# A change to a kernel

A Trainium2 kernel in raw Bass. Each change is traced through the code before it is run; then its result is given, and at the end why.

## The inputs

The reference program's inputs, by name, type and shape:

~~~text
x: float32 [4, 512, 256]
ctx_1024: float32 [4, 1601, 256]
mask_S2_ik0: int32 [1601]
L0_xattn_qkv_w: float32 [768, 256]
L0_xattn_proj_w: float32 [256, 256]
L0_xattn_proj_b: float32 [256]
L0_ffn_ln1_g: float32 [256]
L0_ffn_ln1_b: float32 [256]
L0_ffn_w_qkv: float32 [256, 768]
L0_ffn_b_qkv: float32 [768]
L0_ffn_w_o: float32 [256, 256]
L0_ffn_b_o: float32 [256]
L0_ffn_ln2_g: float32 [256]
L0_ffn_ln2_b: float32 [256]
L0_ffn_gate_w: float32 [256, 8]
L0_ffn_gate_b: float32 [8]
L0_ffn_W1: float32 [8, 256, 1024]
L0_ffn_b1: float32 [8, 1024]
L0_ffn_W2: float32 [8, 1024, 256]
L0_ffn_b2: float32 [8, 256]
~~~

## The kernel

This version passes the check below. Parts that the changes do not touch are left out, as marked.

~~~python
from contextlib import ExitStack
import numpy as np
import concourse.bass as bass
from concourse import mybir
P = 128
F32 = mybir.dt.float32
F32R = mybir.dt.float32r
I32 = mybir.dt.int32
U32 = mybir.dt.uint32
ALU = mybir.AluOpType
ACT = mybir.ActivationFunctionType
AX = mybir.AxisListType.X
PASSES = ((1, 0), (0, 1), (0, 0))
def xattn_moe_kernel(nc, x, ctx_in, mask, qkv_w, proj_w, proj_b, ln1_g, ln1_b, w_qkv, b_qkv, w_o, b_o,
                     ln2_g, ln2_b, gate_w, gate_b, W1, b1, W2, b2, out):
    B, S, D = x.shape
    M = ctx_in.shape[1]
    E, _, DFF = W1.shape
    DC = D // P
    NT = S // P
    MT = -(-M // P)
    ML = M - (MT - 1) * P
    MG = -(-M // 512)
    H = 16
    DK = D // H
    HG = H // 4
    FT = DFF // P
    NB = B * NT
    XSCALE = float(D // 8) ** -0.5
    SSCALE = float(DK) ** -0.5
    EPS = 1e-5
    def mrows(t):
        return P if t < MT - 1 else ML
    def mcols(g):
        return min(512, M - 512 * g)
    def bcast_rows(v, n):
        return v.rearrange("(a n) -> a n", a=1).to_broadcast([P, n])
    with ExitStack() as keep:
        def sb(name, shape, dt=F32, stack=keep):
            return stack.enter_context(nc.sbuf_tensor(name, shape, dt))
        PS = keep.enter_context(nc.psum_tensor("banks", [P, 8, 512], F32))
        def bank(i):
            return PS[:, i, :]
# ... lines 44 to 48 left out
        Wqkv_s = sb("w_qkv_s", [P, 2, DC, 3 * D], F32R)
# ... lines 50 to 58 left out
        bqk_col = sb("bqk_col", [P, 2 * DC])
        mask01 = sb("mask01", [P, MT])
        pile = sb("pile", [P, 2, 2, 4, P], F32R)
        ones_at = sb("ones_at", [P, 1])
        b1_col = sb("b1_col", [P, E * FT])
        tri = sb("before", [P, P])
# ... lines 65 to 67 left out
        x1_rows = nc.dram_tensor("x1_rows", (NB * P, D), F32).ap()
        x2_rows = nc.dram_tensor("x2_rows", (NB * P, D), F32).ap()
        BT = 2 * P
        BODY = 8
        NBLK = -(-(2 * NB * P // BT + E - 1) // BODY) * BODY
        sorted_in = nc.dram_tensor("sorted_in", ((NBLK + 2) * BT, D), F32).ap()
        sorted_out = nc.dram_tensor("sorted_out", (NBLK * BT, D), F32).ap()
        zeroed = keep.enter_context(nc.semaphore("zeroed"))
        ZR = (NBLK + 2) * BT // P
        ZC = ZR // 4
        def clear(sems):
            for s in sems:
                nc.sync.sem_clear(s)
            nc.all_engine_barrier()
        def semaphores(stack, names):
            made = {n: stack.enter_context(nc.semaphore(n)) for n in names.split()}
            return made, list(made.values())
        def chain(eng, sem):
            count = [0]
            def step(ins):
                count[0] += 1
                ins.then_inc(sem, 1)
                eng.wait_ge(sem, count[0])
            return step
        def product(pe, out_ap, lhsT, rhs, k_chunks, first=True, last=True):
            n = 0
            for k in range(k_chunks):
                for a, b in PASSES:
                    ins = pe.matmul(out_ap, lhsT(a, k), rhs(b, k), start=first and n == 0,
                                    stop=last and n == 3 * k_chunks - 1)
                    n += 1
            return ins
# ... lines 100 to 210 left out
        with ExitStack() as bs:
# ... lines 212 to 229 left out
            def inverse_root(pool, stats_ready, rstd_ready, n):
                pool.wait_ge(stats_ready, n)
                pool.tensor_tensor(rstd[:, :], veps[:, :], halves[:, 0:NT], ALU.pow).then_inc(rstd_ready, 1)
            with nc.Fori(0, B) as b:
                with ExitStack() as st:
# ... lines 235 to 256 left out
                    with nc.Block() as block:
                        @block.sync
                        def _(sp):
                            sp.dma_start(xq[:, :, :], xb.rearrange("(t p) d -> p t d", p=P)).then_inc(s["xq_in"], 16)
                            sp.dma_start(cn[:, 0:MT - 1, :], cb[0:(MT - 1) * P, :].rearrange("(t p) d -> p t d", p=P))\
                                .then_inc(s["ctx_in"], 16)
                            sp.dma_start(cn[0:ML, MT - 1, :], cb[(MT - 1) * P:M, :]).then_inc(s["ctx_in"], 16)
                            sp.dma_start(xr[:, :, :].rearrange("p (c r) d -> p c r d", r=2),
                                         xb.rearrange("(c p r) d -> p c r d", p=P, r=2)).then_inc(s["xr_in"], 16)
                            sp.wait_ge(s["xr_in"], 16)
                        @block.gpsimd
                        def _(pool):
                            inverse_root(pool, s["stats"], s["inv"], 1)
                            pool.wait_ge(s["ctx_in"], 32)
                            for t in range(MT):
                                m = mrows(t)
                                pool.tensor_scalar(cm[0:m, 0, t, :], cn[0:m, t, :], mask01[0:m, t:t + 1], None,
                                                   ALU.mult).then_inc(s["cm_hi"], 1)
                            pool.wait_ge(s["xr_in"], 16)
                            for t in range(NT):
                                pool.tensor_tensor(xr[:, t, :], xr[:, t, :], pb_row[:, :], ALU.add).then_inc(s["xr_ready"], 1)
                        @block.tensor
                        def _(pe):
# ... lines 280 to 301 left out
                            def scores(t):
                                if t:
                                    pe.wait_ge(s["p_ready"], t)
                                for g in range(MG):
                                    w = mcols(g) + mcols(g) % 2
                                    ins = product(pe, PS[:, g, 0:w], lambda a, k: qT[:, a, k, t * P:(t + 1) * P],
                                                  lambda a, k: cT[:, a, k, g * 512:g * 512 + w], DC)
                                ins.then_inc(s["s_ps"], 1)
                            def turn_probs(t):
                                pe.wait_ge(s["p_ready"], t + 1)
                                for g in range(MG):
                                    n = t * MG + g
                                    if n >= 2:
                                        pe.wait_ge(s["pT_lo"], n - 1)
                                    for i in range(4 * g, min(4 * g + 4, MT)):
                                        m = mrows(i)
                                        o = (i - 4 * g) * P
                                        ins = pe.transpose(PS[0:m, 4 + n % 2, o:o + P], pr[:, i * P:i * P + m],
                                                           ident[:, :])
                                    ins.then_inc(s["pT_ps"], 1)
# ... lines 322 to 348 left out
                            for r in range(2):
                                pe.wait_ge(s["t_lo"], r + 1)
                                for c in range(DC):
                                    product(pe, PS[:, 2 * r + c, 0:D],
                                            lambda a, k: WvT_s[:, a, k, c * P:(c + 1) * P],
                                            lambda a, k: tT[:, a, r, k * D:(k + 1) * D], DC).then_inc(s["y_ps"], 1)
                        @block.scalar
                        def _(act):
                            def round_off(src, dst, ready, n, done):
                                act.wait_ge(ready, n)
                                act.activation(dst, src, ACT.Copy).then_inc(done, 1)
                            for n, (g, c) in enumerate(groups):
                                w = mcols(g)
# ... lines 362 to 366 left out
                            def exp(t):
                                act.wait_ge(s["s_max"], t + 1)
                                if t:
                                    act.wait_ge(s["pT_ps"], MG * t)
                                act.activation(pr[:, :], PS[:, 0:MG, :].rearrange("p g n -> p (g n)")[:, 0:M],
                                               ACT.Exp, bias=nb[:, t:t + 1], scale=XSCALE,
                                               accum_out=rs[:, t:t + 1]).then_inc(s["p_ready"], 1)
                            exp(0)
                            for t in range(NT):
# ... lines 376 to 388 left out
                                act.activation(ac[:, 0, t, :], PS[:, 6 + t % 2, 0:D], ACT.Copy,
                                               scale=ri[:, t:t + 1]).then_inc(s["ac_hi"], 1)
                            for r in range(2):
                                round_off(bank(4 + r), tT[:, 0, r, :], s["t_ps"], r + 1, s["t_hi"])
                        @block.vector
                        def _(dve):
# ... lines 395 to 398 left out
                            dve.engine_nop().then_inc(s["xn_ready"], 1)
                            def remainder(src, hi, lo, ready, n, done):
                                dve.wait_ge(ready, n)
                                dve.tensor_tensor(lo, src, hi.bitcast(F32), ALU.subtract).then_inc(done, 1)
                            for n, (g, c) in enumerate(groups):
                                w = mcols(g)
# ... lines 405 to 411 left out
                            def row_max(t):
                                dve.wait_ge(s["s_ps"], t + 1)
                                own(dve.tensor_reduce(mx[:, t:t + 1],
                                                      PS[:, 0:MG, :].rearrange("p g n -> p (g n)")[:, 0:M], AX, ALU.max))
                                dve.tensor_scalar(nb[:, t:t + 1], mx[:, t:t + 1], -XSCALE, None, ALU.mult)\
                                    .then_inc(s["s_max"], 1)
                            row_max(0)
                            for t in range(MT):
# ... lines 420 to 425 left out
                            for t in range(NT):
                                for g in range(MG):
# ... lines 428 to 430 left out
                                    remainder(PS[0:m, 4 + n % 2, 0:k * P],
                                              pT[0:m, 0, 4 * g:4 * g + k, :].rearrange("p t n -> p (t n)"),
                                              pT[0:m, 1, 4 * g:4 * g + k, :].rearrange("p t n -> p (t n)"),
                                              s["pT_hi"], n + 1, s["pT_lo"])
                                dve.wait_ge(s["p_ready"], t + 1)
                                dve.reciprocal(ri[:, t:t + 1], rs[:, t:t + 1]).then_inc(s["ac_inv"], 1)
                                if t + 1 < NT:
                                    row_max(t + 1)
                                dve.wait_ge(s["ac_hi"], t + 1)
                                dve.scalar_tensor_tensor(out=ac[:, 1, t, :], in0=PS[:, 6 + t % 2, 0:D],
                                                         scalar=ri[:, t:t + 1], in1=ac[:, 0, t, :].bitcast(F32),
                                                         op0=ALU.mult, op1=ALU.subtract).then_inc(s["ac_lo"], 1)
                            for r in range(2):
                                remainder(bank(4 + r), tT[:, 0, r, :],
# ... lines 445 to 452 left out
                with ExitStack() as st:
# ... lines 454 to 463 left out
                    PG = 4
                    pe_ring = 6
                    pb = sb("s_probs", [P, pe_ring, 4, S], stack=st)
                    oT = sb("s_out_t", [P, HG, S], stack=st)
                    rec = sb("s_inv", [P, NT, H], stack=st)
                    on = sb("s_out", [P, NT, D], stack=st)
                    x2 = sb("x2", [P, NT, D], stack=st)
                    oS = hT
                    s, every = semaphores(st, "stats inv hn_ready own hT_ps h32_ready hT_hi hT_lo qk_ps qk_hi qk_lo v_ps v_ready "
                                              "pile_ps q_piled k_piled s_ps s_max m_ps m_hi m_lo m_rows st_ps p_ready pv_done o_ps "
                                              "oT_ready on_ps on_ready oS_ps oS_hi oS_lo x2_ps x2_ready h0_ready h0b stored")
                    LAG = 26
                    UNITS = H * NT
                    def s_unit(i):
                        return i // NT, i % NT
                    def t_unit(j):
                        return j // (4 * NT), (j // 4) % NT, j % 4
                    with nc.Block() as block:
                        @block.sync
                        def _(sp):
                            sp.dma_start(x1_rows[bass.ds(b * S, S), :].rearrange("(t p) d -> p t d", p=P), x1[:, :, :])\
                                .then_inc(s["stored"], 16)
                            for g in range(HG):
                                sp.wait_ge(s["m_lo"], g + 1)
                                for h in range(4):
                                    row = 64 * (h % 2) + 3 * DK
                                    sp.dma_start(Qs[row:row + 2, (4 * g + h) // 2, :].bitcast(F32),
                                                 m2[h:h + 1, g, :, :].bitcast(F32))\
                                        .then_inc(s["m_rows"], 16)
                            for t in range(NT):
                                sp.wait_ge(s["x2_ready"], t + 1)
# ... lines 495 to 497 left out
                        def _(pool):
                            inverse_root(pool, s["stats"], s["inv"], 1)
                            pool.memset(va[:, :, :, DK:32], 1.0)
                            inverse_root(pool, s["stats"], s["inv"], 2)
                            pool.wait_ge(s["h0_ready"], 1)
                            for t in range(NT):
                                pool.tensor_tensor(h0[:, t, :], h0[:, t, :], bo_row[:, :], ALU.add).then_inc(s["h0b"], 1)
                        @block.tensor
                        def _(pe):
                            def turn(src, b0, done):
                                for c in range(DC):
                                    for t in range(NT):
                                        ins = pe.transpose(PS[:, b0 + c, t * P:(t + 1) * P],
                                                           src[:, t, c * P:(c + 1) * P], ident[:, :])
                                    ins.then_inc(done, 1)
                            pe.wait_ge(s["hn_ready"], 1)
                            turn(hn, 0, s["hT_ps"])
                            pe.wait_ge(s["hT_lo"], DC)
                            for n in range(2 * DC):
                                product(pe, bank(2 + n), lambda a, k: Wqkv_s[:, a, k, n * P:(n + 1) * P],
                                        lambda a, k: hT[:, a, k, :], DC).then_inc(s["qk_ps"], 1)
                            for t in range(NT):
                                product(pe, PS[:, (6, 7, 0, 1)[t], 0:D], lambda a, k: hT[:, a, k, t * P:(t + 1) * P],
                                        lambda a, k: Wqkv_s[:, a, k, 2 * D:3 * D], DC).then_inc(s["v_ps"], 1)
                            pe.wait_ge(s["qk_lo"], 2 * DC)
                            for n in range(H):
                                at, q_or_k = n // 2, n % 2
                                if n >= 4:
                                    pe.wait_ge(s[("q_piled", "k_piled")[q_or_k]], at - 1)
                                for part in range(2):
                                    ins = pe.matmul(bank(2 + n % 4), pile[:, q_or_k, part, at % 4, :],
                                                    qk[:, part, q_or_k * DC + at // 4, :], start=part == 0, stop=part == 1)
                                ins.then_inc(s["pile_ps"], 1)
                            pe.wait_ge(s["v_ready"], NT)
                            pe.wait_ge(s["q_piled"], H // 2)
                            pe.wait_ge(s["k_piled"], H // 2)
                            def pv(u):
                                g, kt = u // NT, u % NT
                                pe.wait_ge(s["p_ready"], 4 * u + 4)
                                if kt == 0 and g:
                                    pe.wait_ge(s["oT_ready"], g)
                                for h in range(4):
                                    ins = pe.matmul(PS[32 * h:32 * h + 32, 6, :], va[:, kt, 4 * g + h, :],
                                                    pb[:, u % pe_ring, h, :], start=kt == 0, stop=kt == NT - 1)
                                ins.then_inc(s["pv_done"], 1)
                            for i in range(UNITS + LAG + 8):
                                if i < UNITS:
                                    h, qt = s_unit(i)
                                    r = 64 * (h % 2)
                                    if i >= 3:
                                        pe.wait_ge(s["s_max"], i - 2)
                                    pe.matmul(bank(i % 3), Qs[r:r + 3 * DK, h // 2, qt * P:(qt + 1) * P],
                                              Ks[r:r + 3 * DK, h // 2, :], start=True, stop=True).then_inc(s["s_ps"], 1)
                                if i % 16 == 2 and 1 <= i // 16 <= HG:
                                    g = i // 16 - 1
                                    pe.wait_ge(s["s_max"], 16 * (g + 1))
                                    if g:
                                        pe.wait_ge(s["m_lo"], g)
                                    for qt in range(NT):
                                        ins = pe.transpose(PS[0:4, 7, qt * P:(qt + 1) * P], mx[:, qt, 4 * g:4 * g + 4],
                                                           ident[:, :])
                                    ins.then_inc(s["m_ps"], 1)
                                j = i - LAG
                                if 0 <= j < UNITS:
                                    g, kt, hh = t_unit(j)
                                    h = 4 * g + hh
                                    r = 64 * (h % 2)
                                    if j % 16 == 0:
                                        pe.wait_ge(s["m_rows"], 64 * (g + 1))
                                    if j >= 3:
                                        pe.wait_ge(s["p_ready"], j - 2)
                                    pe.matmul(bank(3 + j % 3), Ks[r:r + 3 * DK + 2, h // 2, kt * P:(kt + 1) * P],
                                              Qs[r:r + 3 * DK + 2, h // 2, :], start=True, stop=True).then_inc(s["st_ps"], 1)
                                u = (j - 6) // 4
                                if j >= 6 and (j - 6) % 4 == 0 and u < UNITS // 4 and u % PG == PG - 1:
                                    for n in range(u - PG + 1, u + 1):
                                        pv(n)
                            pe.wait_ge(s["oT_ready"], HG)
                            for t in range(NT):
                                for g in range(HG):
# ... lines 578 to 582 left out
                            for t in range(NT):
                                product(pe, PS[:, t, 0:D], lambda a, k: oS[:, a, k, t * P:(t + 1) * P],
                                        lambda a, k: Wo_s[:, a, k, :], DC).then_inc(s["x2_ps"], 1)
                        @block.scalar
                        def _(act):
                            for c in range(DC):
                                act.wait_ge(s["hT_ps"], c + 1)
                                act.activation(h32[:, c, :], bank(c), ACT.Identity, bias=cols[:, 1, c:c + 1],
                                               scale=cols[:, 0, c:c + 1]).then_inc(s["h32_ready"], 1)
                                act.wait_ge(s["h32_ready"], c + 1)
                                act.activation(hT[:, 0, c, :], h32[:, c, :], ACT.Copy).then_inc(s["hT_hi"], 1)
                            for n in range(2 * DC):
                                act.wait_ge(s["qk_ps"], n + 1)
                                act.activation(qk[:, 0, n, :], bank(2 + n), ACT.Identity, bias=bqk_col[:, n:n + 1])\
                                    .then_inc(s["qk_hi"], 1)
                            for n in range(1, H, 2):
                                act.wait_ge(s["pile_ps"], n + 1)
                                act.activation(Ks[:, n // 2, :], bank(2 + n % 4), ACT.Identity, bias=ones_at[:, 0:1])\
                                    .then_inc(s["k_piled"], 1)
                            def keep_o(g):
                                act.wait_ge(s["pv_done"], NT * (g + 1))
                                act.activation(oT[:, g, :], bank(6), ACT.Copy).then_inc(s["oT_ready"], 1)
                            def round_max(g):
                                act.wait_ge(s["m_ps"], g + 1)
                                act.activation(m2[:, g, 0, :], PS[0:4, 7, :], ACT.Copy, scale=-1.0).then_inc(s["m_hi"], 1)
                            round_max(0)
                            for j in range(UNITS):
                                if j % 16 == 10 and j // 16 + 1 < HG:
                                    round_max(j // 16 + 1)
                                u = j // 4
                                if j % 4 == 0 and u >= pe_ring:
                                    act.wait_ge(s["pv_done"], u - pe_ring + 1)
                                act.wait_ge(s["st_ps"], j + 1)
                                act.activation(pb[:, u % pe_ring, j % 4, :], bank(3 + j % 3), ACT.Exp, scale=SSCALE)\
                                    .then_inc(s["p_ready"], 1)
                                if j % 16 == 4 and j > 16:
                                    keep_o(j // 16 - 1)
                            keep_o(HG - 1)
                            for c in range(DC):
                                act.wait_ge(s["oS_ps"], c + 1)
                                act.activation(oS[:, 0, c, :], bank(4 + c), ACT.Copy).then_inc(s["oS_hi"], 1)
                        @block.vector
                        def _(dve):
# ... lines 626 to 630 left out
                            def h_lo(n, c):
                                dve.wait_ge(s["hT_hi"], n)
                                dve.tensor_tensor(hT[:, 1, c, :], h32[:, c, :], hT[:, 0, c, :].bitcast(F32), ALU.subtract)\
                                    .then_inc(s["hT_lo"], 1)
                            for c in range(DC):
                                h_lo(c + 1, c)
                            for n in range(2 * DC):
                                dve.wait_ge(s["qk_hi"], n + 1)
                                dve.scalar_tensor_tensor(out=qk[:, 1, n, :], in0=bank(2 + n), scalar=bqk_col[:, n:n + 1],
                                                         in1=qk[:, 0, n, :].bitcast(F32), op0=ALU.add,
                                                         op1=ALU.subtract).then_inc(s["qk_lo"], 1)
                            for t in range(NT):
                                dve.wait_ge(s["v_ps"], t + 1)
                                dve.tensor_tensor(va[:, t, :, 0:DK],
                                                  PS[:, (6, 7, 0, 1)[t], 0:D].rearrange("p (h d) -> p h d", h=H),
                                                  bv_row[:, :].rearrange("p (h d) -> p h d", h=H), ALU.add)\
                                    .then_inc(s["v_ready"], 1)
                            for n in range(0, H, 2):
                                dve.wait_ge(s["pile_ps"], n + 1)
                                dve.tensor_copy(Qs[:, n // 2, :], bank(2 + n % 4)).then_inc(s["q_piled"], 1)
                            def max_lo(g):
                                dve.wait_ge(s["m_hi"], g + 1)
                                dve.scalar_tensor_tensor(out=m2[:, g, 1, :], in0=PS[0:4, 7, :], scalar=-1.0,
                                                         in1=m2[:, g, 0, :].bitcast(F32), op0=ALU.mult,
                                                         op1=ALU.subtract).then_inc(s["m_lo"], 1)
                            for i in range(UNITS):
                                h, qt = s_unit(i)
                                dve.wait_ge(s["s_ps"], i + 1)
                                dve.tensor_reduce(mx[:, qt, h:h + 1], bank(i % 3), AX, ALU.max).then_inc(s["s_max"], 1)
                                if i % 16 == 4 and i > 16:
                                    max_lo(i // 16 - 1)
                            max_lo(HG - 1)
                            for t in range(NT):
                                o = PS[:, t, :].rearrange("p (h d) -> p h d", d=32)
                                dve.wait_ge(s["on_ps"], t + 1)
                                own(dve.reciprocal(rec[:, t, :], o[:, :, DK]))
                                dve.tensor_tensor(on[:, t, :].rearrange("p (h d) -> p h d", h=H), o[:, :, 0:DK],
                                                  rec[:, t, :].unsqueeze(2).to_broadcast([P, H, DK]), ALU.mult)\
# ... lines 669 to 674 left out
                            for t in range(NT):
                                dve.wait_ge(s["x2_ps"], t + 1)
                                dve.tensor_tensor(x2[:, t, :], PS[:, t, 0:D], h0[:, t, :], ALU.add).then_inc(s["x2_ready"], 1)
                    clear(every)
        with ExitStack() as est:
# ... lines 680 to 683 left out
            TT = BT // P
            PIECE = DC * DFF // 4
            def expert_of(sp, j):
                return sp.value_load(block_expert[0:1, bass.ds(j, 1)], min_val=0, max_val=E - 1)
            def load_weights(sp, e, k, w_in):
                sp.dma_start(w1r[:, k % 2], W1[bass.ds(e, 1)].rearrange("a (c p) f -> p (a c) f", p=P)).then_inc(w_in, 16)
                sp.dma_start(w2r[:, k % 2], W2[bass.ds(e, 1)].rearrange("a (c p) d -> p (a c) d", p=P)).then_inc(w_in, 16)
                sp.dma_start(b1c[:, k % 4, :], b1_col[:, bass.ds(e * FT, FT)]).then_inc(w_in, 16)
            def piece(ap, i, n):
                size = DC * DFF // n
                return ap.rearrange("p c f -> p (c f)")[:, i * size:(i + 1) * size]
            def w1_piece(ap, i):
                return ap[:, i % DC, i // DC * (DFF // 2):(i // DC + 1) * (DFF // 2)]
            def w1_high(act, k, i, done):
                act.activation(w1_piece(w1s[:, k % 2, 0], i), w1_piece(w1r[:, k % 2], i), ACT.Copy).then_inc(done, 1)
            def w1_low(dve, k, i, ready, n, done):
                dve.wait_ge(ready, n)
                dve.tensor_tensor(w1_piece(w1s[:, k % 2, 1], i), w1_piece(w1r[:, k % 2], i),
                                  w1_piece(w1s[:, k % 2, 0], i).bitcast(F32), ALU.subtract).then_inc(done, 1)
            def w2_high(dve, k, i, done):
                dve.tensor_copy(piece(w2s[:, k % 2, 0], i, 2), piece(w2r[:, k % 2], i, 2)).then_inc(done, 1)
            def w2_low(pool, k, i, ready, n, done):
                pool.wait_ge(ready, n)
                pool.tensor_tensor(piece(w2s[:, k % 2, 1], i, 2), piece(w2r[:, k % 2], i, 2),
                                   piece(w2s[:, k % 2, 0], i, 2).bitcast(F32), ALU.subtract).then_inc(done, 1)
            with ExitStack() as st:
                x1a = sb("x1_all", [P, NB, D], stack=st)
# ... lines 711 to 739 left out
                loaded = [st.enter_context(nc.semaphore(f"rows_in_{b}")) for b in range(B)]
                def by_token(w):
                    return w.unsqueeze(2).to_broadcast([P, NB, E])
                def by_expert(w):
                    return w.unsqueeze(1).to_broadcast([P, NB, E])
                with nc.Block() as block:
                    @block.sync
                    def _(sp):
                        for b in range(B):
                            for dst, src in ((base, x2_rows), (x1a, x1_rows)):
                                sp.dma_start(dst[:, b * NT:(b + 1) * NT, :],
                                             src[b * S:(b + 1) * S, :].rearrange("(t p) d -> p t d", p=P))\
                                    .then_inc(loaded[b], 16)
# ... lines 753 to 775 left out
                    def _(pool):
# ... lines 777 to 782 left out
                        for t in range(NB):
                            for k in range(2):
                                pool.indirect_dma_start(
                                    out=sorted_in[:, :], out_offset=bass.IndirectOffsetOnAxis(ap=slot[:, k, t:t + 1], axis=0),
                                    in_=hx[:, t, :], in_offset=None).then_inc(s["scattered"], 16)
                        pool.wait_ge(s["scattered"], 32 * NB)
                    @block.tensor
                    def _(pe):
                        def turn(b):
                            pe.wait_ge(s["h_ready"], NT * (b + 1))
                            for c in range(DC):
                                n = b * DC + c
                                if n >= 4:
                                    pe.wait_ge(s["h32_ready"], n - 3)
                                for t in range(NT):
                                    ins = pe.transpose(PS[:, n % 4, t * P:(t + 1) * P],
                                                       hx[:, b * NT + t, c * P:(c + 1) * P], ident[:, :])
                                ins.then_inc(s["hT_ps"], 1)
# ... lines 801 to 907 left out
            with ExitStack() as st:
# ... lines 909 to 911 left out
                RING = 3
# ... lines 913 to 918 left out
                def turn(pe, k):
                    for c in range(DC):
                        for t in range(TT):
                            ins = pe.transpose(PS[:, 7, c * BT + t * P:c * BT + (t + 1) * P],
                                               xs[:, k % 2, t, c * P:(c + 1) * P], ident[:, :])
                    ins.then_inc(s["xT_ps"], 1)
                def x_high(act, k, c, n):
                    act.activation(x32[:, c, :], PS[:, 7, c * BT:(c + 1) * BT], ACT.Identity,
                                   bias=cols[:, 3, c:c + 1], scale=cols[:, 2, c:c + 1]).then_inc(s["x32_ready"], 1)
                    act.wait_ge(s["x32_ready"], n)
                    act.activation(xT[:, k % 2, 0, c, :], x32[:, c, :], ACT.Copy).then_inc(s["xT_hi"], 1)
                def x_low(dve, k, c, n):
                    dve.wait_ge(s["xT_hi"], n)
                    dve.tensor_tensor(xT[:, k % 2, 1, c, :], x32[:, c, :], xT[:, k % 2, 0, c, :].bitcast(F32),
                                      ALU.subtract).then_inc(s["xT_lo"], 1)
                def load_x(sp, j, buf):
                    sp.dma_start(xs[:, buf], sorted_in[bass.ds(j * BT, BT), :].rearrange("(t p) d -> p t d", p=P))\
                        .then_inc(s[f"x_in_{buf}"], 16)
                with nc.Block() as block:
                    @block.sync
                    def _(sp):
                        load_weights(sp, expert_of(sp, 0), 0, s["w_in_0"])
                        load_x(sp, 0, 0)
                        load_x(sp, 1, 1)
                        load_weights(sp, expert_of(sp, 1), 1, s["w_in_1"])
                        sp.wait_ge(s["w_in_1"], 48)
                        sp.wait_ge(s["x_in_1"], 16)
                    @block.tensor
                    def _(pe):
                        pe.wait_ge(s["x_in_0"], 16)
                        turn(pe, 0)
                    @block.scalar
                    def _(act):
                        act.wait_ge(s["w_in_0"], 48)
                        for i in range(4):
                            w1_high(act, 0, i, s["w1_hi"])
                        for c in range(DC):
                            act.wait_ge(s["xT_ps"], 1)
                            x_high(act, 0, c, c + 1)
                    @block.gpsimd
                    def _(pool):
                        for i in range(2):
                            w2_low(pool, 0, i, s["w2_hi"], i + 1, s["w2_lo"])
                    @block.vector
                    def _(dve):
                        dve.wait_ge(s["w_in_0"], 48)
                        for i in range(2):
                            w2_high(dve, 0, i, s["w2_hi"])
                        for i in range(4):
                            w1_low(dve, 0, i, s["w1_hi"], i + 1, s["w1_lo"])
                        for c in range(DC):
                            x_low(dve, 0, c, c + 1)
# ... lines 971 to 975 left out
                            def store(k):
                                sp.wait_ge(s["y_ready"], TT * (k + 1))
                                sp.dma_start(sorted_out[bass.ds((it * BODY + k) * BT, BT), :]
                                             .rearrange("(t p) d -> p t d", p=P), ys[:, k % 2]).then_inc(s[f"y_stored_{k % 2}"], 16)
# ... lines 980 to 996 left out
                        def _(pool):
                            for k in range(BODY):
                                for i in range(2):
                                    w2_low(pool, k + 1, i, s["w2_hi"], 2 * k + i + 1, s["w2_lo"])
                        @block.tensor
                        def _(pe):
                            def hidden(u):
                                k, f = u // FT, u % FT
                                if f == 0 and k:
                                    pe.wait_ge(s["xT_lo"], DC * k)
                                    pe.wait_ge(s["w1_lo"], 4 * k - 2)
                                if f == FT // 2 and k:
                                    pe.wait_ge(s["w1_lo"], 4 * k)
                                if u >= RING:
                                    pe.wait_ge(s["hid_ready"], u - RING + 1)
                                product(pe, PS[:, u % RING, 0:BT], lambda a, c: w1s[:, k % 2, a, c, f * P:(f + 1) * P],
                                        lambda a, c: xT[:, k % 2, a, c, :], DC).then_inc(s["hid_ps"], 1)
# ... lines 1014 to 1039 left out
                            def next_x(k, c):
                                act.wait_ge(s["xT_ps"], k)
                                if k >= 2:
                                    act.wait_ge(s["xT_lo"], DC * (k - 2) + c + 1)
                                    act.wait_ge(s["hid_ps"], (k - 1) * FT)
                                x_high(act, k, c, DC * (k - 1) + c + 1)
# ... lines 1046 to 1065 left out
                            def keep_y(k):
                                dve.wait_ge(s["used"], (k + 1) * FT)
                                if k >= 2:
                                    dve.wait_ge(s[f"y_stored_{k % 2}"], 16 * (k // 2))
                                for t in range(TT):
                                    dve.tensor_copy(ys[:, k % 2, t, :], PS[:, 3 + 2 * (k % 2) + t, 0:D])\
                                        .then_inc(s["y_ready"], 1)
# ... lines 1073 to 1092 left out
            with ExitStack() as st:
                yg = sb("expert_rows", [P, NB, 2, D], stack=st)
                s, every = semaphores(st, "own stored out_ready")
                got = [st.enter_context(nc.semaphore(f"picked_in_{t}")) for t in range(NB)]
# ... lines 1097 to 1099 left out
                    def _(sp):
                        for t in range(0, NB, 2):
                            sp.wait_ge(s["out_ready"], t + 2)
                            sp.dma_start(ov[:, t // 2], base[:, t:t + 2, :]).then_inc(s["stored"], 16)
                        sp.wait_ge(s["stored"], 16 * NB // 2)
                    @block.gpsimd
                    def _(pool):
                        for t in range(NB):
                            for k in range(2):
                                pool.indirect_dma_start(
                                    out=yg[:, t, k, :], out_offset=None, in_=sorted_out[:, :],
                                    in_offset=bass.IndirectOffsetOnAxis(ap=slot[:, k, t:t + 1], axis=0))\
                                    .then_inc(got[t], 16)
                    @block.vector
                    def _(dve):
                        own = chain(dve, s["own"])
                        for t in range(NB):
                            dve.wait_ge(got[t], 32)
                            own(dve.scalar_tensor_tensor(out=base[:, t, :], in0=yg[:, t, 0, :], scalar=gate[:, 0, t:t + 1],
                                                         in1=base[:, t, :], op0=ALU.mult, op1=ALU.add))
                            dve.scalar_tensor_tensor(out=base[:, t, :], in0=yg[:, t, 1, :], scalar=gate[:, 1, t:t + 1],
                                                     in1=base[:, t, :], op0=ALU.mult, op1=ALU.add).then_inc(s["out_ready"], 1)
_INS = ['x', 'ctx_1024', 'mask_S2_ik0', 'L0_xattn_qkv_w', 'L0_xattn_proj_w', 'L0_xattn_proj_b', 'L0_ffn_ln1_g',
        'L0_ffn_ln1_b', 'L0_ffn_w_qkv', 'L0_ffn_b_qkv', 'L0_ffn_w_o', 'L0_ffn_b_o', 'L0_ffn_ln2_g', 'L0_ffn_ln2_b',
        'L0_ffn_gate_w', 'L0_ffn_gate_b', 'L0_ffn_W1', 'L0_ffn_b1', 'L0_ffn_W2', 'L0_ffn_b2']
def kernel(**inputs):
# ... lines 1126 to 1131 left out
    for name in _INS:
        a = _np.ascontiguousarray(inputs[name])
        arrays[f"in_{name}_dram"] = a
        args.append(nc.dram_tensor(f"in_{name}_dram", a.shape, _mybir.dt.from_np(a.dtype), kind="ExternalInput").ap())
    args.append(nc.dram_tensor("out_0_dram", (4, 512, 256), _mybir.dt.float32, kind="ExternalOutput").ap())
# ... lines 1137 to 1140 left out
~~~

## The check

Each version is built for the chip and then run in the instruction-level simulator with its race detector on. The run must end, and the outputs must be finite and agree with the reference within bounds. A version can fail by a data race, a semaphore race, a deadlock, NaN or inf, wrong values, a read of memory that it has not written, or a refusal by the build. The simulator fills memory that was never written with NaN and refuses most reads of bytes that still belong to an earlier tile.

## Change 1, to the kernel above

~~~diff
--- before.py
+++ after.py
@@ -470,9 +470,9 @@
                     x2 = sb("x2", [P, NT, D], stack=st)
                     oS = hT
                     s, every = semaphores(st, "stats inv hn_ready own hT_ps h32_ready hT_hi hT_lo qk_ps qk_hi qk_lo v_ps v_ready "
-                                              "pile_ps q_piled k_piled s_ps s_max m_ps m_hi m_lo m_rows st_ps p_ready pv_done o_ps "
+                                              "pile_ps q_piled k_piled late_piled s_ps s_max m_ps m_lo m_rows st_ps p_ready pv_done o_ps "
                                               "oT_ready on_ps on_ready oS_ps oS_hi oS_lo x2_ps x2_ready h0_ready h0b stored")
-                    LAG = 26
+                    LAG = 24
                     UNITS = H * NT
                     def s_unit(i):
                         return i // NT, i % NT
@@ -510,27 +510,32 @@
                                         ins = pe.transpose(PS[:, b0 + c, t * P:(t + 1) * P],
                                                            src[:, t, c * P:(c + 1) * P], ident[:, :])
                                     ins.then_inc(done, 1)
+                            def project(n, b0):
+                                f = n % 2 * DC + n // 2
+                                product(pe, bank(b0), lambda a, k: Wqkv_s[:, a, k, f * P:(f + 1) * P],
+                                        lambda a, k: hT[:, a, k, :], DC).then_inc(s["qk_ps"], 1)
+                            def project_v(t):
+                                product(pe, PS[:, 5 + t // 2, t % 2 * D:(t % 2 + 1) * D],
+                                        lambda a, k: hT[:, a, k, t * P:(t + 1) * P],
+                                        lambda a, k: Wqkv_s[:, a, k, 2 * D:3 * D], DC).then_inc(s["v_ps"], 1)
+                            def pile_up(n, b0):
+                                at, q_or_k = n // 2, n % 2
+                                pe.wait_ge(s["qk_lo"], 2 * (at // 4) + 2)
+                                for part in range(2):
+                                    ins = pe.matmul(bank(b0), pile[:, q_or_k, part, at % 4, :],
+                                                    qk[:, part, q_or_k * DC + at // 4, :], start=part == 0, stop=part == 1)
+                                ins.then_inc(s["pile_ps"], 1)
                             pe.wait_ge(s["hn_ready"], 1)
                             turn(hn, 0, s["hT_ps"])
                             pe.wait_ge(s["hT_lo"], DC)
-                            for n in range(2 * DC):
-                                product(pe, bank(2 + n), lambda a, k: Wqkv_s[:, a, k, n * P:(n + 1) * P],
-                                        lambda a, k: hT[:, a, k, :], DC).then_inc(s["qk_ps"], 1)
-                            for t in range(NT):
-                                product(pe, PS[:, (6, 7, 0, 1)[t], 0:D], lambda a, k: hT[:, a, k, t * P:(t + 1) * P],
-                                        lambda a, k: Wqkv_s[:, a, k, 2 * D:3 * D], DC).then_inc(s["v_ps"], 1)
-                            pe.wait_ge(s["qk_lo"], 2 * DC)
-                            for n in range(H):
-                                at, q_or_k = n // 2, n % 2
+                            for n in range(2):
+                                project(n, 2 + n)
+                            for n in range(H // 2):
                                 if n >= 4:
-                                    pe.wait_ge(s[("q_piled", "k_piled")[q_or_k]], at - 1)
-                                for part in range(2):
-                                    ins = pe.matmul(bank(2 + n % 4), pile[:, q_or_k, part, at % 4, :],
-                                                    qk[:, part, q_or_k * DC + at // 4, :], start=part == 0, stop=part == 1)
-                                ins.then_inc(s["pile_ps"], 1)
-                            pe.wait_ge(s["v_ready"], NT)
-                            pe.wait_ge(s["q_piled"], H // 2)
-                            pe.wait_ge(s["k_piled"], H // 2)
+                                    pe.wait_ge(s[("q_piled", "k_piled")[n % 2]], n // 2 - 1)
+                                pile_up(n, 4 + n % 4)
+                            pe.wait_ge(s["q_piled"], H // 4)
+                            pe.wait_ge(s["k_piled"], H // 4)
                             def pv(u):
                                 g, kt = u // NT, u % NT
                                 pe.wait_ge(s["p_ready"], 4 * u + 4)
@@ -546,8 +551,19 @@
                                     r = 64 * (h % 2)
                                     if i >= 3:
                                         pe.wait_ge(s["s_max"], i - 2)
+                                    if i == UNITS // 2:
+                                        pe.wait_ge(s["late_piled"], H // 2)
                                     pe.matmul(bank(i % 3), Qs[r:r + 3 * DK, h // 2, qt * P:(qt + 1) * P],
                                               Ks[r:r + 3 * DK, h // 2, :], start=True, stop=True).then_inc(s["s_ps"], 1)
+                                if i in (0, 2):
+                                    project(2 + i // 2, 3 + i // 2)
+                                if i in (4, 5, 6, 7):
+                                    project_v(i - 4)
+                                if 8 <= i < 8 + H // 2:
+                                    n = i - 8
+                                    if n >= 2:
+                                        pe.wait_ge(s["late_piled"], n - 1)
+                                    pile_up(H // 2 + n, 3 + n % 2)
                                 if i % 16 == 2 and 1 <= i // 16 <= HG:
                                     g = i // 16 - 1
                                     pe.wait_ge(s["s_max"], 16 * (g + 1))
@@ -562,6 +578,9 @@
                                     g, kt, hh = t_unit(j)
                                     h = 4 * g + hh
                                     r = 64 * (h % 2)
+                                    if j == 0:
+                                        pe.wait_ge(s["late_piled"], H // 2)
+                                        pe.wait_ge(s["v_ready"], NT)
                                     if j % 16 == 0:
                                         pe.wait_ge(s["m_rows"], 64 * (g + 1))
                                     if j >= 3:
@@ -591,24 +610,30 @@
                                                scale=cols[:, 0, c:c + 1]).then_inc(s["h32_ready"], 1)
                                 act.wait_ge(s["h32_ready"], c + 1)
                                 act.activation(hT[:, 0, c, :], h32[:, c, :], ACT.Copy).then_inc(s["hT_hi"], 1)
-                            for n in range(2 * DC):
+                            def round_qk(n, b0):
                                 act.wait_ge(s["qk_ps"], n + 1)
-                                act.activation(qk[:, 0, n, :], bank(2 + n), ACT.Identity, bias=bqk_col[:, n:n + 1])\
+                                f = n % 2 * DC + n // 2
+                                act.activation(qk[:, 0, f, :], bank(b0), ACT.Identity, bias=bqk_col[:, f:f + 1])\
                                     .then_inc(s["qk_hi"], 1)
-                            for n in range(1, H, 2):
+                            def keep_stack(n, b0, done):
                                 act.wait_ge(s["pile_ps"], n + 1)
-                                act.activation(Ks[:, n // 2, :], bank(2 + n % 4), ACT.Identity, bias=ones_at[:, 0:1])\
-                                    .then_inc(s["k_piled"], 1)
+                                if n % 2:
+                                    ins = act.activation(Ks[:, n // 2, :], bank(b0), ACT.Identity, bias=ones_at[:, 0:1])
+                                else:
+                                    ins = act.activation(Qs[:, n // 2, :], bank(b0), ACT.Copy)
+                                ins.then_inc(done, 1)
+                            for n in range(2):
+                                round_qk(n, 2 + n)
+                            for n in range(1, H // 2, 2):
+                                keep_stack(n, 4 + n % 4, s["k_piled"])
+                            for n in range(2, 4):
+                                round_qk(n, 1 + n)
+                            for n in range(H // 2):
+                                keep_stack(H // 2 + n, 3 + n % 2, s["late_piled"])
                             def keep_o(g):
                                 act.wait_ge(s["pv_done"], NT * (g + 1))
                                 act.activation(oT[:, g, :], bank(6), ACT.Copy).then_inc(s["oT_ready"], 1)
-                            def round_max(g):
-                                act.wait_ge(s["m_ps"], g + 1)
-                                act.activation(m2[:, g, 0, :], PS[0:4, 7, :], ACT.Copy, scale=-1.0).then_inc(s["m_hi"], 1)
-                            round_max(0)
                             for j in range(UNITS):
-                                if j % 16 == 10 and j // 16 + 1 < HG:
-                                    round_max(j // 16 + 1)
                                 u = j // 4
                                 if j % 4 == 0 and u >= pe_ring:
                                     act.wait_ge(s["pv_done"], u - pe_ring + 1)
@@ -634,32 +659,40 @@
                                     .then_inc(s["hT_lo"], 1)
                             for c in range(DC):
                                 h_lo(c + 1, c)
-                            for n in range(2 * DC):
+                            def qk_low(n, b0):
+                                f = n % 2 * DC + n // 2
                                 dve.wait_ge(s["qk_hi"], n + 1)
-                                dve.scalar_tensor_tensor(out=qk[:, 1, n, :], in0=bank(2 + n), scalar=bqk_col[:, n:n + 1],
-                                                         in1=qk[:, 0, n, :].bitcast(F32), op0=ALU.add,
+                                dve.scalar_tensor_tensor(out=qk[:, 1, f, :], in0=bank(b0), scalar=bqk_col[:, f:f + 1],
+                                                         in1=qk[:, 0, f, :].bitcast(F32), op0=ALU.add,
                                                          op1=ALU.subtract).then_inc(s["qk_lo"], 1)
-                            for t in range(NT):
+                            def keep_v(t):
                                 dve.wait_ge(s["v_ps"], t + 1)
                                 dve.tensor_tensor(va[:, t, :, 0:DK],
-                                                  PS[:, (6, 7, 0, 1)[t], 0:D].rearrange("p (h d) -> p h d", h=H),
+                                                  PS[:, 5 + t // 2, t % 2 * D:(t % 2 + 1) * D].rearrange("p (h d) -> p h d", h=H),
                                                   bv_row[:, :].rearrange("p (h d) -> p h d", h=H), ALU.add)\
                                     .then_inc(s["v_ready"], 1)
-                            for n in range(0, H, 2):
-                                dve.wait_ge(s["pile_ps"], n + 1)
-                                dve.tensor_copy(Qs[:, n // 2, :], bank(2 + n % 4)).then_inc(s["q_piled"], 1)
-                            def max_lo(g):
-                                dve.wait_ge(s["m_hi"], g + 1)
+                            def round_max(g):
+                                dve.wait_ge(s["m_ps"], g + 1)
+                                own(dve.tensor_scalar(m2[:, g, 0, :], PS[0:4, 7, :], -1.0, None, ALU.mult))
                                 dve.scalar_tensor_tensor(out=m2[:, g, 1, :], in0=PS[0:4, 7, :], scalar=-1.0,
                                                          in1=m2[:, g, 0, :].bitcast(F32), op0=ALU.mult,
                                                          op1=ALU.subtract).then_inc(s["m_lo"], 1)
+                            for n in range(2):
+                                qk_low(n, 2 + n)
+                            for n in range(0, H // 2, 2):
+                                dve.wait_ge(s["pile_ps"], n + 1)
+                                dve.tensor_copy(Qs[:, n // 2, :], bank(4 + n % 4)).then_inc(s["q_piled"], 1)
                             for i in range(UNITS):
                                 h, qt = s_unit(i)
                                 dve.wait_ge(s["s_ps"], i + 1)
                                 dve.tensor_reduce(mx[:, qt, h:h + 1], bank(i % 3), AX, ALU.max).then_inc(s["s_max"], 1)
-                                if i % 16 == 4 and i > 16:
-                                    max_lo(i // 16 - 1)
-                            max_lo(HG - 1)
+                                if i in (1, 3):
+                                    qk_low(2 + i // 2, 3 + i // 2)
+                                if i in (5, 6, 7, 8):
+                                    keep_v(i - 5)
+                                if i % 16 == 3 and i > 16:
+                                    round_max(i // 16 - 1)
+                            round_max(HG - 1)
                             for t in range(NT):
                                 o = PS[:, t, :].rearrange("p (h d) -> p h d", d=32)
                                 dve.wait_ge(s["on_ps"], t + 1)
~~~

### Trace

1. The diff, hunk by hunk.
 - Semaphores: `late_piled` added, `m_hi` removed; `LAG` goes from 26 to 24.
 - Tensor queue: `project`, `project_v` and `pile_up` replace the straight loops. Banks: first projections 2, 3; first stacks 4 to 7; late projections 3, 4; V in banks 5, 6 (two halves each); late stacks 3, 4.
 - In the score loop: `late_piled` waited at i = 32, and `late_piled` and `v_ready` waited at j = 0.
 - Scalar queue: `round_qk`, `keep_stack`; `round_max` removed.
 - Vector queue: `qk_low`, `keep_v`, `round_max`; the Q copy is cut to half.

2. Sizes. The output is (4, 512, 256), so D = 256, DC = 2, S = 512, NT = 4, H = 16, DK = 16, HG = 4, UNITS = 64. `project(n)` uses f = n%2*2 + n//2: n = 0,1,2,3 gives f = 0,2,1,3. In `qk`, index `q_or_k*DC + at//4` puts Q at 0,1 and K at 2,3. `pile_up` for at 0..3 reads f 0 and 2, with `qk_lo` >= 2; for at 4..7 it reads 1 and 3, with `qk_lo` >= 4. The map and counts agree.

3. First banks on PE. `turn(hn, 0, ...)` fills banks 0, 1. Projections in 2, 3 touch nothing old. Stacks n = 0..3 go to banks 4..7. n = 4 reuses bank 4 after `q_piled` >= 1, n = 5 bank 5 after `k_piled` >= 1, n = 6 bank 6 after `q_piled` >= 2, n = 7 bank 7 after `k_piled` >= 2. Readers: the vector queue takes n = 0,2,4,6 from banks 4,6,4,6; the scalar queue 1,3,5,7 from 5,7,5,7. Each wait covers the previous reader. Closed.

4. Start of the score loop. `q_piled` >= 4 and `k_piled` >= 4 cover Qs, Ks columns 0..3, heads 0..7 (h//2), units i = 0..31. i = 0 writes bank 0, last read by `h32` on scalar and perhaps nothing else; PE waited `hT_lo` >= 2, which follows `hT_hi`, hence the `h32` activations. Bank 1 likewise. i = 2 writes bank 2, read by `round_qk(0)` and `qk_low(0)`; PE passed `qk_lo` >= 2 in `pile_up`. Closed.

5. Late projections. i = 0: `project(2, 3)` writes bank 3, whose readers `round_qk(1, 3)` and `qk_low(1, 3)` ended before `qk_lo` = 2. i = 2: `project(3, 4)` writes bank 4, last read as stack n = 4 on vector, third `q_piled`; PE waited 4. Scalar: `round_qk(2, 3)`, `round_qk(3, 4)` with `1 + n`. Vector: i = 1 gives `qk_low(2, 3)`, i = 3 gives `qk_low(3, 4)`. Banks match.

6. Does vector wait for something PE issues later? At i = 1 vector waits `qk_hi` 3, from scalar after `qk_ps` 3, issued by PE after score 0. PE score 3 waits `s_max` >= 1, satisfied by vector unit 0. At vector i = 3 the `qk_low(3)` needs `qk_ps` 4, issued after score 2. PE then runs 4 (s_max 2), 5 (3), 6 (4): all increments precede or follow without a loop. Closed.

7. V. i = 4,5 write bank 5 halves 0 and 1; i = 6,7 bank 6 halves. Bank 5 was last read for stack n = 5 by scalar, `k_piled` = 3; PE waited 4. Bank 6: stack n = 6, `q_piled` = 4. Closed there. Two groups share a bank: `project_v(4→0)` finishes, then `project_v(1)` starts with `start=True` on columns 256..511. The Trainium skill's PSUM page states that `first_mm` clears bits, not data, over the whole bank; group 0 is complete, so its values stay.

8. Question: does vector read the half-0 data of bank 5 while PE writes half 1? `keep_v(0)` runs at vector i = 5, after `s_ps` >= 6. On PE, score 5 is issued after `project_v(0)` (end of i = 4), and `project_v(1)` follows score 5 directly with no wait on `v_ready`. So vector unit 5 reduces bank 2, then `keep_v(0)` waits `v_ps` >= 1, already met, and reads bank 5, columns 0..255. PE meanwhile writes bank 5, columns 256..511, for 6 fp32r matmuls of N = 256. Score 6 waits `s_max` >= 4 only and does not matter here.

9. Is that pair ordered? PE order: project_v(0), score 5, project_v(1). Its waits before `project_v(1)` are `s_max` >= 3 at i = 5. Vector's `keep_v(0)` waits `s_ps` >= 6 and `v_ps` >= 1. Nothing in `keep_v(0)` waits for `v_ps` >= 2, and nothing in `project_v(1)` waits for `v_ready` >= 1. The bytes are disjoint, but the bank and all four quadrants are the same. The PSUM page says any two different engines on one bank and quadrant at once raise `PSUM_COLLISION`, disjoint columns included, and its rule is to guard by bank and quadrant. In time: score 5 signals `s_ps` 6; vector reduces 512 columns, about 0.6 µs, then reads. The six N = 256 matmuls last about 0.7 µs warm at N/2.4 each, longer if float32r passes cost more. The overlap is plausible, and in any case unordered.

10. The second pair, bank 6: `project_v(2)` at i = 6, `project_v(3)` at i = 7; `keep_v(2)` at vector i = 7 waits `v_ps` 3 and `s_ps` 8. Score 7 precedes `project_v(3)` on PE, so again the read of half 0 and the write of half 1 are unordered. In the old code each V tile had its own bank (6, 7, 0, 1), so no such pair existed.

11. Late stacks. i = 8..15, n = 0..7, banks 3, 4. `pile_up(8)` waits `qk_lo` >= 2*(4//4)+2 = 4, so banks 3, 4 are read out. n >= 2 waits `late_piled` >= n - 1, one increment per scalar read in order: closed. `late_piled` >= 8 at j = 0 (i = 24) covers all. Scalar reads banks `3 + n % 2` for n of the same parity as PE. Columns 4..7 of Qs and Ks are written by scalar only, and read from i = 32.

12. Does the j loop reuse banks safely? j = 0 at i = 24 writes bank 3, j = 1 bank 4, j = 2 bank 5, `v_ready` >= 4 closing banks 5 and 6. `pv` writes bank 6 after j >= 6. Closed.

13. Max rows. Transpose at i = 18 writes bank 7, last read for stack n = 7, `k_piled` = 4. Vector `round_max(0)` at i = 19 needs `m_ps` 1, issued after score 18; score 19 waits `s_max` 17. Fine. It raises `m_lo`, sync copies rows, `m_rows` >= 64 at i = 24: four DMAs of 16 = 64. Those write Qs rows 48..49 or 112..113 of columns 0, 1. For g = 2, 3 the columns 4..7 rows are overwritten after the scalar `keep_stack`: the sync wait is `m_lo` >= 3, whose `s_max` is past 48, after `late_piled` 8 at i = 32. Ordered. The next transpose at i = 34 waits `m_lo` >= 1.
 The last: i = 66 waits `s_max` >= 64, vector's `round_max(3)` follows. `round_max(2)` is at vector i = 51, transpose at PE i = 50. No cycle. `own(...)` orders the hi write before the lo read.

14. `m2` hi is now written by vector `tensor_scalar` into fp32r, SBUF, from PSUM partitions 0..3: legal operands. The scalar copy of Q with `ACT.Copy` likewise. Rounding to fp32r by vector already occurs in `tensor_copy` into Qs. The definition of `own` is in a left-out part (lines 626 to 630), though the attention code already calls it.

15. Weighing. Every byte-level hand-off closes and no wait cycle appears. What stays open is step 9: PE writes one half of bank 5 (and 6) while vector reads the other half, with no semaphore between. The disjoint columns do not help, since the conflict is by bank, and the check names a bank conflict among data races. The remaining doubt is whether that conflict is seen on the simulated schedule. The forecast is a data race at `project_v(1)` against `keep_v(0)`.

Verdict before the run: it fails with a data race (chance of passing: 30 in 100).

### Result

The version failed with a data race.

~~~text
PsumBankConflict: PSUM bank conflict (core 0): DVE READ(banks) and the earlier PE WRITE(banks) both use PSUM bank 5, partitions 0-31, and nothing orders them: the earlier instruction is PE instruction #477 and engine DVE is only synchronized with PE instructions through #471.
Prior Instruction I-1167 :  PE Matmult out=[dt.float32@banks_set+2816:[[4096, 128], [1, 256]]] in=[dt.float32r@w_qkv_s_set+1280:[[3072, 128], [1, 256]], dt.float32r@h_ts_set+640:[[2048, 128], [1, 128]]] start_tensor_calc=False stop_tensor_calc=True tile_size=(128, 128) tile_position=(0, 0)  update:S[v_ps]++1
Current Instruction I-1878 : DVE TensorTensor wait:S[v_ps]>=1 out=[dt.float32@v_ones_set:[[2048, 128], [32, 16], [1, 16]]] in=[dt.float32@banks_set+2560:[[4096, 128], [1, 256]], dt.float32@b_v_row_set:[[256, 128], [1, 256]]] op=AluOpType.add  update:S[v_ready]++1
~~~

## Trying a fix

Step 9 found this fault. DVE waits only for `v_ps` >= 1 and reads bank 5 from offset 2560, while PE's I-1167 writes offset 2816, the other half, in `project_v(1)`. Step 10 names the bank 6 twin. A repair must order each bank's two writes before either read; one wait in `keep_v` mends both.

~~~diff
--- before.py
+++ after.py
@@ -667,5 +667,5 @@
                                                          op1=ALU.subtract).then_inc(s["qk_lo"], 1)
                             def keep_v(t):
-                                dve.wait_ge(s["v_ps"], t + 1)
+                                dve.wait_ge(s["v_ps"], t // 2 * 2 + 2)
                                 dve.tensor_tensor(va[:, t, :, 0:DK],
                                                   PS[:, 5 + t // 2, t % 2 * D:(t % 2 + 1) * D].rearrange("p (h d) -> p h d", h=H),
~~~

The waits become 2, 2, 4, 4, so both halves of bank 5 or 6 are written before `keep_v` reads one. No cycle arises: `project_v(1)` follows score 5, which needs `s_max` 3, and `project_v(3)` follows score 7, which needs 5; vector has signalled 6 and 8 before its waits. Later writers of both banks come after `v_ready` reaches 4. The remaining risk is a fault hidden in left-out lines, such as the reuse of banks after the score loop. Chance of passing: 88 in 100.

The patched version passed the check.

The run confirms that the wait in `keep_v` cures the fault in the simulator; the patched version was not run on a chip. Only the waits of `keep_v(0)` and `keep_v(2)` change, from 1 to 2 and from 3 to 4. What is given up is the overlap of `keep_v(0)` with `project_v(1)`, and of `keep_v(2)` with `project_v(3)`. The try's "must" is too strict: the opposite order, with `project_v(1)` waiting for `v_ready` >= 1 and `project_v(3)` for `v_ready` >= 3, would also keep the read and the write apart. The printed code shows no further place to mend.

## Why change 1 failed

The deciding rule is the Trainium skill's PSUM page: two engines may not use one bank and quadrant at once, disjoint columns included. The original kept each V tile in its own bank, `(6, 7, 0, 1)[t]`, so the wait for `t + 1` was enough. By the page a chip could raise `PSUM_COLLISION` and give the reader wrong data when the accesses overlap; not run.

The trace in hindsight. The forecast was right, and steps 8 and 9 decided it. One statement in step 15 is not supported: the check as printed lists a data race but does not name a bank conflict among data races. The run shows that the checker counts it as one, which settles the doubt left in that step. Step 10's second pair, bank 6, was not reported, but the patched version removes it too: `keep_v(2)` waits `v_ps` >= 4. Step 9's overlap times are estimates and were not measured on a chip. Step 11 says that columns 4 to 7 of Qs are written by scalar only. That is false: as step 13 says, the sync queue's DMAs for g = 2 and 3 later overwrite rows 48, 49, 112 and 113 there. Step 13's last sentence rested on the definition of `own`, which, as step 14 says, is left out. The patched version, unchanged outside `keep_v`, passed, which bears out in the simulator that no other hand-off of the change failed.

To carry over. When a change packs two matmul outputs into halves of one PSUM bank, check that the read of the first half by another engine and the write of the second half are ordered, either way round, wherever they share a quadrant. The conflict goes by bank and quadrant, and disjoint columns do not help.
